# A change to a kernel

A Trainium2 kernel in raw Bass. Each change is traced through the code before it is run; then its result is given, and at the end why.

## The inputs

From the reference program:

~~~python
kernel_name = 'mk_gnn_preln_d1_gnn_r8_b86b4c'
_drawn_inputs = setup_inputs
def setup_inputs(seed: int=0):
    np.random.seed(seed)
    _w = jnp.asarray
    def _rec_inputs():
        import jax
        import jax.numpy as jnp
        _gk = jax.random.key(seed)
        x = -0.000202 + 1 * jax.random.normal(jax.random.fold_in(_gk, 1), (12500, 64), jnp.float32)
        src = jax.random.randint(jax.random.fold_in(_gk, 2), (400000,), 0, 12500, jnp.int32)
        dst = jax.random.randint(jax.random.fold_in(_gk, 3), (400000,), 0, 12500, jnp.int32)
        _o = jnp.argsort(dst, stable=True)
        src = src[_o]
        dst = dst[_o]
        return (x, src, dst)
    x, src, dst = _rec_inputs()
    def _L0_gnn_setup():
        import jax, jax.numpy as jnp
        import numpy as np
        N = 12500
        E = 150000
        D = 64
        L = 3
        key = jax.random.key(seed)
        ks = jax.random.split(key, 8)
        s = 1.0 / np.float32(np.sqrt(D))
        x = jax.random.normal(ks[0], (N, D), jnp.float32)
        edge_index = jax.random.randint(ks[1], (2, E), 0, N, dtype=jnp.int32)
        W1 = jax.random.normal(ks[2], (L, D, D), jnp.float32) * s
        b1 = jnp.zeros((L, D), jnp.float32)
        W2 = jax.random.normal(ks[3], (L, D, D), jnp.float32) * s
        b2 = jnp.zeros((L, D), jnp.float32)
        Wf = jax.random.normal(ks[4], (D, D), jnp.float32) * s
        bf = jnp.zeros((D,), jnp.float32)
        return {'x': x, 'edge_index': edge_index, 'W1': W1, 'b1': b1, 'W2': W2, 'b2': b2, 'Wf': Wf, 'bf': bf}
    _L0_gnn_all = _L0_gnn_setup()
    _L0_gnn_in = {k: v for k, v in _L0_gnn_all.items() if k in ('W1', 'b1', 'W2', 'b2', 'Wf', 'bf')}
    del _L0_gnn_all
    return {'x': x, 'src': src, 'dst': dst, 'L0_gnn_W1': _L0_gnn_in['W1'], 'L0_gnn_b1': _L0_gnn_in['b1'], 'L0_gnn_W2': _L0_gnn_in['W2'], 'L0_gnn_b2': _L0_gnn_in['b2'], 'L0_gnn_Wf': _L0_gnn_in['Wf'], 'L0_gnn_bf': _L0_gnn_in['bf']}
def setup_inputs(seed=0):
    import zlib
    import numpy as np
    out = dict(_drawn_inputs(seed))
    spreads = {'L0_gnn_b1': (0.0, 0.1), 'L0_gnn_b2': (0.0, 0.1), 'L0_gnn_bf': (0.0, 2.0)}
    factors = {'x': 119.276}
    for name, (base, spread) in spreads.items():
        noise = np.random.default_rng([zlib.crc32(name.encode()), seed]).standard_normal(out[name].shape)
        drawn = base * np.exp(spread * noise) if base else spread * noise
        out[name] = jnp.asarray(drawn.astype(out[name].dtype))
    for name, factor in factors.items():
        out[name] = (out[name] * factor).astype(out[name].dtype)
    return out
~~~

## The kernel

This version passes the check below. Parts that the changes do not touch are left out, as marked.

~~~python
from contextlib import ExitStack
import numpy as np
import concourse.bass as bass
from concourse import mybir
from concourse.alu_op_type import AluOpType as ALU
F32, F16, F8 = mybir.dt.float32, mybir.dt.float16, mybir.dt.float8e4
I32, U16, U8 = mybir.dt.int32, mybir.dt.uint16, mybir.dt.uint8
ACT = mybir.ActivationFunctionType
AX = mybir.AxisListType
ds = bass.ds
P = 128
N, D, L, E = 12500, 64, 3, 400000
KT = -(-N // P)
NP = KT * P
TAIL = N - (KT - 1) * P
GN = 4
HALF = NP // 2
HALF_T = KT // 2
HI = P // GN
LO = HALF // HI
TG = P // GN
MAIN, OVER = 128, 64
WIN = MAIN + OVER
GRAN = 16
ROWS = E // GRAN
FAN = 32
TOP = -(-ROWS // FAN)
LAST_START = ROWS - WIN // GRAN
WT = -(-KT * TG // P)
PAIRS = TG // 2
TRIO = 3
WAVE = 4
MAINS = 2 * WAVE
WKEYS = WAVE * TRIO
BATCH = 2
KINDS = 3
KEYS = KINDS * PAIRS * TRIO
NIBBLE = 16
COUNT_UNIT = 2.0 ** -9
LO_BITS = 9
PK = 100
PC = E // PK
ROUND = 12582912.0
BIG = 1 << 24
HOTS = 4
PSLOTS = 3
BUILD = KT // 2
TB = PAIRS // BATCH
IB = 2 * TB
TW = PAIRS // WAVE
IW = 2 * TW
WB = WAVE // BATCH
KEEP_LAG = 2
WITH = LO + 2
NB = 448
SBB = 4
SBC = NB * SBB
SBH = SBC // 2
SBT = SBC // P
SB = NP // SBC
CK = 7
CH = KT // CK
RING = 4
WIDE = 2
SLOT_LOADS = [len(range(s, CH, RING)) for s in range(RING)]
ORDER = [c for c in range(CH) if c % SB < SB - 1] + [SB - 1, CH - 1]
EARLY = CH - 2
EARLY_PEAKS = 2 * (SB - 1)
SCALED = 2.0 ** 10
SCALED_LIMIT = 2.0 ** 15
EPS = 1e-5
LN_SUM_TO_MEAN = 1.0 / D
def gnn_kernel(nc, x, src, dst, W1, b1, W2, b2, Wf, bf, out):
    ctx = ExitStack()
    with ctx:
        def sb(name, shape, dt):
            return ctx.enter_context(nc.sbuf_tensor(name, shape, dt))
        def sem(name):
            return ctx.enter_context(nc.semaphore(name))
        def scratch(name, shape, dt):
            return nc.dram_tensor(name, shape, dt, kind="Internal").ap()
# ... lines 82 to 90 left out
        hT = sb("hT", [P, NP], F32)
        msg = sb("msg", [P, KT, D], F32)
        parts = sb("parts", [P, KT, P], F16)
# ... lines 94 to 101 left out
        ident16 = sb("ident16", [P, P], F16)
        ones = sb("ones", [P, P], F32)
        ones16 = sb("ones16", [P, 2], F16)
        iota = sb("iota", [P, LO], F16)
        node_i = sb("node_i", [P, WT], I32)
        node = sb("node", [P, WT], F32)
        node_hi = sb("node_hi", [P, WT], F32)
        cnt = sb("cnt", [P, WT], F32)
        row = sb("row", [P, WT], F32)
        row_i = sb("row_i", [P, WT], I32)
# ... lines 112 to 119 left out
        ARENA = 95232
        arena = sb("arena", [P, ARENA], U8)
        def view(at, shape, dt, rows=P):
            size = {F32: 4, I32: 4, F16: 2, U8: 1}[dt]
            n = size * int(np.prod(shape))
            assert at % 4 == 0 and at + n <= ARENA
            v = arena[0:rows, at:at + n].bitcast(dt)
            if len(shape) == 2:
                v = v.rearrange("p (a b) -> p a b", a=shape[0])
            if len(shape) == 3:
                v = v.rearrange("p (a b c) -> p a b c", a=shape[0], b=shape[1])
            return v, at + n
        dst_t, at = view(0, [PC], I32, PK)
        src_t, at = view(at, [PC], I32, PK)
        pa, at = view(at, [PC], F32, PK)
        pb, at = view(at, [PC], F32, PK)
        pc, at = view(at, [PC], I32, PK)
        firsts, at = view(at, [ROWS // PK], I32, PK)
        first_i, at = view(at, [TOP], I32, 1)
        first_f, at = view(at, [TOP], F32, 1)
        keys, at = view(0, [4 * WT, KEYS], F16)
        win, end = view(at, [WT, WIN], I32)
        win_row, end = view(end, [WT, WIN], I32)
        win_rowf = win_row.bitcast(F32)
        fan, end = view(end, [WT, FAN], I32)
        fan_f, _ = view(at, [WT, FAN], F32)
        compare, _ = view(at, [TOP], F32)
        col_key, end = view(ARENA - 2 * KINDS * WT * 2 * P, [WT, 2 * P], F16)
        row_key, end = view(end, [WT, 2 * P], F16)
        weight, end = view(end, [WT, 2 * P], F16)
        assert end <= ARENA
        hot_c, at = view(at, [HOTS, WKEYS, WITH], F16)
        hot_r, at = view(at, [HOTS, WKEYS, P], F16)
        stage, at = view(at, [2 * TG, LO], U8)
        key_now = sb("key_now", [P, 2, KEYS, 2], F16)
# ... lines 155 to 157 left out
        row_edges, _ = view(ARENA - 2 * BUILD * IB * 2 * BATCH, [BUILD * IB, 2 * BATCH], F16)
        ring, at = view(0, [RING, CK * SBH], U8)
        spread, at = view(at, [WIDE, 2, CK * SBH], U8)
        zP, at = view(at, [SBC], F32)
        U, at = view(at, [SBC], F32, D)
        hN, at = view(at, [SBC], F32, D)
        V, at = view(at, [SBC], F32, D)
        x_t, at = view(at, [SBT, D], F32)
        out_t, at = view(at, [SBT, D], F32)
        tile_h, at = view(0, [D], F32)
        tile_agg, at = view(at, [D], F32)
        tile_x, at = view(at, [D], F32)
        tile_z, at = view(at, [D], F32)
        tile_hn, at = view(at, [D], F32)
        tile_m, at = view(at, [D], F32)
        zT_g, at = view(at, [P], F32, D)
        uT_g, at = view(at, [P], F32, D)
        hT_g, at = view(at, [P], F32, D)
        vT_g, at = view(at, [P], F32, D)
        e_dst, at = view(at, [1], I32)
        e_src, at = view(at, [1], I32)
        e_to, at = view(at, [1], I32)
        e_srcf, at = view(at, [1], F32)
        e_seen, at = view(at, [1], F32)
        e_msg, at = view(at, [D], F32)
        e_agg, at = view(at, [D], F32)
        e_diag, at = view(at, [P], F32)
        e_same, at = view(at, [P], F32)
        e_before, at = view(at, [P], F32)
        below, at = view(at, [P], F32)
        ps = ctx.enter_context(nc.psum_tensor("ps", [P, 8, 512], F32))
        s = {n: sem(n) for n in (
            "dst_loaded", "src_loaded", "x_loaded", "weights_loaded", "constants_made", "pad_made", "x_padded",
            "firsts_made", "firsts_stored", "tops_loaded", "tops_cast", "tops_spread",
            "packed_made", "packed_stored", "rows_found", "fans_gathered", "starts_found", "windows_gathered",
            "vector_chain", "variance_made", "root_made", "h0_made", "h0_stored", "h0_turned", "h0_kept", "h_zeroed",
            "keys_made", "keys_turned", "keys_kept", "keys_copied", "overs_copied", "rows_made", "hots_made", "overs_weighted", "inverses_made", "batch_multiplied", "batch_kept",
            "counts_stored_0", "counts_stored_1",
            "h_copied", "hidden0_done", "hidden0_kept", "message0_done", "message_kept",
            "peak_found", "peak_made", "peak_shared", "scale_made", "upper_made", "parts_made",
# ... lines 198 to 202 left out
            "tensor", "scalar", "vector", "loaded", "stored", "zeros_made", "agg_cleared", "below_made")}
        es = [{n: sem(f"edges_{n}_{l}") for n in (
            "dst_loaded", "src_loaded", "messages", "sums", "vector", "tensor", "added")} for l in range(L)]
        counts_loaded = [sem(f"counts_loaded_{r}") for r in range(RING)]
        counts_stored = [s["counts_stored_0"], s["counts_stored_1"]]
        chain = [0]
        def link(ins, eng):
            chain[0] += 1
            ins.then_inc(s["vector_chain"], 1)
            eng.wait_ge(s["vector_chain"], chain[0])
        passed = {e: sem(f"waits_passed_{e}") for e in ("sync", "scalar", "tensor", "gpsimd")}
        def wait_alone(eng, semaphore, value):
            eng.wait_ge(semaphore, value)
            if not isinstance(value, int):
                eng.sem_inc(passed[{"SP": "sync", "Activation": "scalar", "PE": "tensor", "Pool": "gpsimd"}[eng.engine.name]], 1)
        TILE_SIGNALS = {"tensor": [3] + [6] * (L - 1) + [4], "scalar": [2] + [4] * (L - 1) + [3],
                        "vector": [2] + [3] * (L - 1) + [3], "loaded": [16] + [32] * (L - 1) + [48],
                        "stored": [16] + [32] * (L - 1) + [16]}
        EDGE_CHUNKS = E // P
        def tiles_before(kind, l, t):
            each = TILE_SIGNALS[kind]
            return t * each[l + 1] + KT * sum(each[:l + 1])
        def general(eng, tile, edges):
            eng.wait_ge(s["verdict"], 1)
            fine = eng.value_load(good_i[0:1, 0:1], min_val=0, max_val=1)
            with eng.If(fine < 1):
                for l in range(-1, L):
                    if tile is not None:
                        with eng.Fori(0, KT - 1) as i:
                            tile(l, i)
                        tile(l, KT - 1)
                    if edges is not None and l < L - 1:
                        edges(l + 1)
        block = ctx.enter_context(nc.Block())
        @block.sync
        def _(sp):
            sp.dma_start(dst_t, dst.rearrange("(p c) -> p c", p=PK)).then_inc(s["dst_loaded"], 16)
            sp.dma_start(src_t, src.rearrange("(p c) -> p c", p=PK)).then_inc(s["src_loaded"], 16)
            weights = [(W1s[0:D], W1.rearrange("l k m -> k l m")), (W1s[D:P], W1.rearrange("l k m -> k l m")),
                       (W2s[:], W2.rearrange("l k m -> k l m")), (Wfs[:], Wf), (b1s[:], b1.rearrange("l d -> d l")),
# ... lines 243 to 259 left out
            sp.wait_ge(s["h0_made"], 1)
            sp.dma_start(h0_dram.rearrange("(k p) d -> p k d", p=P), msg[:]).then_inc(s["h0_stored"], 16)
            with sp.Fori(0, BUILD) as i:
                for u in range(2):
                    wait_alone(sp, s["batch_kept"], i * IB + (u + 1) * TB)
                    sp.dma_start(counts_dram[ds(i * 2 + u, 1)].rearrange("k g p n -> p (k g) n"),
                                 stage[:, u * TG:(u + 1) * TG, :]).then_inc(counts_stored[u], 16)
            sp.wait_ge(counts_stored[0], 16 * BUILD)
            sp.wait_ge(counts_stored[1], 16 * BUILD)
            def load_stretch(sbase, l, first):
                g = sbase + l * SB
                for c in range(CH):
                    r = c % RING
# ... lines 273 to 327 left out
            def edges(l):
                sp.wait_ge(gs["stored"], tiles_before("stored", l, 0))
                sp.wait_ge(gs["zeros_made"], 1)
                sp.dma_start(agg_dram.rearrange("(k p) d -> p k d", p=P), msg[:]).then_inc(gs["agg_cleared"], 16)
                sp.wait_ge(gs["agg_cleared"], 16 * (l + 1))
                with sp.Fori(0, EDGE_CHUNKS) as c:
                    sp.dma_start(e_dst, dst[ds(c * P, P)].unsqueeze(1)).then_inc(es[l]["dst_loaded"], 16)
                    sp.dma_start(e_src, src[ds(c * P, P)].unsqueeze(1)).then_inc(es[l]["src_loaded"], 16)
                    wait_alone(sp, es[l]["added"], c * 16 + 16)
            general(sp, tile, edges)
        @block.gpsimd
        def _(pool):
            nc.gpsimd.memset(msg[:, KT - 1, :], 0.0).then_inc(s["x_padded"], 1)
            pool.wait_ge(s["x_padded"], 1)
            pool.dma_start(msg[:, 0:KT - 1, :], x[0:(KT - 1) * P, :].rearrange("(k p) d -> p k d", p=P)).then_inc(
                s["x_loaded"], 16)
            pool.dma_start(msg[0:TAIL, KT - 1, :], x[(KT - 1) * P:N, :]).then_inc(s["x_loaded"], 16)
            nc.gpsimd.memset(pad_i[:], BIG).then_inc(s["pad_made"], 1)
            nc.gpsimd.memset(ones16[:], 1.0).then_inc(s["constants_made"], 1)
            nc.gpsimd.memset(ones[:], 1.0).then_inc(s["constants_made"], 1)
            nc.gpsimd.iota(iota[:], pattern=[[1, LO]], base=0, channel_multiplier=0,
                           allow_small_or_imprecise_dtypes=True).then_inc(s["constants_made"], 1)
            nc.gpsimd.iota(node_i[:], pattern=[[GN * P, WT]], base=0, channel_multiplier=GN).then_inc(
                s["constants_made"], 1)
            pool.wait_ge(s["constants_made"], 4)
            nc.gpsimd.affine_select(out=ident[:], in_=ones[:], compare_op=ALU.is_equal, fill=0.0, base=0,
                                    pattern=[[-1, P]], channel_multiplier=1).then_inc(s["constants_made"], 1)
            pool.wait_ge(s["constants_made"], 5)
            nc.gpsimd.tensor_copy(ident16[:], ident[:]).then_inc(s["constants_made"], 1)
            pool.wait_ge(s["constants_made"], 6)
            nc.gpsimd.memset(hT[D:P, :], 0.0).then_inc(s["h_zeroed"], 1)
            pool.wait_ge(s["h_zeroed"], 1)
            pool.wait_ge(s["rows_found"], 1)
            pool.wait_ge(s["firsts_stored"], 32)
            for t in range(WT):
                pool.indirect_dma_start(fan[:, t, :], None, firsts_dram.rearrange("(r f) -> r f", f=FAN),
                                        bass.IndirectOffsetOnAxis(ap=row_i[:, t:t + 1], axis=0)).then_inc(
                    s["fans_gathered"], 16)
            pool.wait_ge(s["starts_found"], 1)
            pool.wait_ge(s["packed_stored"], 16)
            for t in range(WT):
                pool.indirect_dma_start(win[:, t, :], None, packed_dram.rearrange("(r f) -> r f", f=GRAN),
                                        bass.IndirectOffsetOnAxis(ap=start_i[:, t:t + 1], axis=0)).then_inc(
                    s["windows_gathered"], 16)
            pool.wait_ge(s["h0_kept"], -(-KT // 4))
            pool.wait_ge(s["keys_kept"], WT)
            def copy_keys(i, u, first):
                if not first:
                    pool.wait_ge(s["hots_made"], ((i - 1) * 2 + u + 1) * TW)
                tile_keys = keys[:, ds(i * 2 + u, 1), :].rearrange("p a k -> p (a k)")
                nc.gpsimd.tensor_copy(key_now[:, u, :, :], tile_keys.unsqueeze(2).to_broadcast([P, KEYS, 2])).then_inc(
                    s["keys_copied"], 1)
                if not first:
                    pool.wait_ge(s["overs_weighted"], ((i - 1) * 2 + u + 1) * TB)
                weights = tile_keys[:, 2 * PAIRS * TRIO:].rearrange("p (b c) -> p b c", c=WKEYS)[:, :, MAINS:WKEYS]
                nc.gpsimd.tensor_copy(over_weight[:, u, :, :], weights).then_inc(s["overs_copied"], 1)
            def prepare(i, first):
                if not first:
                    pool.wait_ge(s["hidden0_done"], i)
                nc.gpsimd.tensor_copy(hS[:], hT[0:D, ds(i * 2 * P, 2 * P)]).then_inc(s["h_copied"], 1)
                for q in range(IW):
                    u, slot = q // TW, q % HOTS
                    if q % TW == 0:
                        wait_alone(pool, s["keys_copied"], i * 2 + u + 1)
                    if not first or q >= HOTS:
                        wait_alone(pool, s["batch_multiplied"], i * IB + (q - HOTS + 1) * WB)
# ... lines 394 to 422 left out
            def edges(l):
                if l == 0:
                    nc.gpsimd.affine_select(out=below, in_=ones[:], compare_op=ALU.is_gt, fill=0.0, base=0,
                                            pattern=[[-1, P]], channel_multiplier=1).then_inc(gs["below_made"], 1)
                with pool.Fori(0, EDGE_CHUNKS) as c:
                    wait_alone(pool, es[l]["dst_loaded"], c * 16 + 16)
                    pool.indirect_dma_start(e_msg, None, m_dram, bass.IndirectOffsetOnAxis(ap=e_dst, axis=0)).then_inc(
                        es[l]["messages"], 16)
                    wait_alone(pool, es[l]["src_loaded"], c * 16 + 16)
                    pool.indirect_dma_start(e_agg, None, agg_dram, bass.IndirectOffsetOnAxis(ap=e_src, axis=0)).then_inc(
                        es[l]["sums"], 16)
                    wait_alone(pool, es[l]["vector"], c * 7 + 7)
                    pool.indirect_dma_start(agg_dram, bass.IndirectOffsetOnAxis(ap=e_to, axis=0), e_agg, None,
                                            bounds_check=NP - 1, oob_is_err=False).then_inc(es[l]["added"], 16)
            general(pool, None, edges)
        @block.vector
        def _(dve):
            v = nc.vector
            dve.wait_ge(s["dst_loaded"], 16)
            v.tensor_copy(firsts, dst_t.rearrange("p (c g) -> p c g", g=GRAN)[:, :, 0]).then_inc(s["firsts_made"], 1)
            dve.wait_ge(s["src_loaded"], 16)
            link(v.tensor_scalar(pa, src_t, 1.0 / LO, -0.5 + 1.0 / 1024, ALU.mult, ALU.add), dve)
            link(v.tensor_scalar(pb, pa, ROUND, ROUND, ALU.add, ALU.subtract), dve)
            link(v.scalar_tensor_tensor(pc, pb, -float(LO), src_t, ALU.mult, ALU.add), dve)
            link(v.tensor_scalar(pa, src_t, float(HALF), HI - 0.5, ALU.is_ge, ALU.mult), dve)
            link(v.tensor_tensor(pb, pb, pa, ALU.subtract), dve)
            link(v.scalar_tensor_tensor(pa, dst_t, float(HI), pb, ALU.mult, ALU.add), dve)
            link(v.tensor_scalar(dst_t, pa, float(1 << LO_BITS), None, ALU.mult), dve)
            v.tensor_tensor(pc, dst_t, pc, ALU.bitwise_or).then_inc(s["packed_made"], 1)
            dve.wait_ge(s["constants_made"], 4)
            link(v.tensor_copy(node[:], node_i[:]), dve)
            link(v.tensor_scalar(node_hi[:], node[:], float(HI), None, ALU.mult), dve)
            dve.wait_ge(s["tops_loaded"], 16)
            v.tensor_copy(first_f, first_i).then_inc(s["tops_cast"], 1)
            dve.wait_ge(s["tops_spread"], 1)
            dve.wait_ge(s["packed_stored"], 16)
            half = TOP // 2
            tops = ps[:, 0:2, 0:half]
            comp = compare.rearrange("p (a b) -> p a b", a=2)
            for t in range(WT):
                link(v.tensor_scalar(comp, tops, node[:, t:t + 1], None, ALU.is_lt), dve)
                link(v.tensor_reduce(cnt[:, t:t + 1], comp, AX.XY, ALU.add), dve)
            link(v.tensor_scalar(row[:], cnt[:], -1.0, 0.0, ALU.add, ALU.max), dve)
            v.tensor_copy(row_i[:], row[:]).then_inc(s["rows_found"], 1)
            dve.wait_ge(s["x_loaded"], 32)
            sq = parts[:].rearrange("p k c -> p (k c)").bitcast(F32).rearrange("p (k d) -> p k d", d=D)
            mean, var, inv, tmp = (stat[:, j, :] for j in range(4))
            def wide(a):
                return a.unsqueeze(2).to_broadcast([P, KT, D])
            link(v.tensor_reduce(mean, msg[:], AX.X, ALU.add), dve)
            link(v.tensor_scalar(mean, mean, LN_SUM_TO_MEAN, None, ALU.mult), dve)
            link(v.tensor_tensor(msg[:], msg[:], wide(mean), ALU.subtract), dve)
            link(v.tensor_tensor(sq, msg[:], msg[:], ALU.mult), dve)
            link(v.tensor_reduce(var, sq, AX.X, ALU.add), dve)
            v.tensor_scalar(var, var, LN_SUM_TO_MEAN, EPS, ALU.mult, ALU.add).then_inc(s["variance_made"], 1)
            dve.wait_ge(s["root_made"], 1)
            link(v.reciprocal(inv, inv), dve)
            link(v.tensor_tensor(tmp, inv, inv, ALU.mult), dve)
            link(v.tensor_tensor(tmp, tmp, var, ALU.mult), dve)
            link(v.tensor_scalar(tmp, tmp, -0.5, 1.5, ALU.mult, ALU.add), dve)
            link(v.tensor_tensor(inv, inv, tmp, ALU.mult), dve)
            v.scalar_tensor_tensor(msg[:], msg[:], 0.0, wide(inv), ALU.max, ALU.mult).then_inc(s["h0_made"], 1)
            dve.wait_ge(s["fans_gathered"], 16 * WT)
            nodes = node[:].unsqueeze(2).to_broadcast([P, WT, FAN])
            link(v.tensor_tensor(fan_f, fan, nodes, ALU.is_lt), dve)
            link(v.tensor_reduce(cnt[:], fan_f, AX.X, ALU.add), dve)
            link(v.tensor_scalar(cnt[:], cnt[:], -1.0, 0.0, ALU.add, ALU.max), dve)
            link(v.scalar_tensor_tensor(row[:], row[:], float(FAN), cnt[:], ALU.mult, ALU.add), dve)
            v.tensor_scalar(start_i[:], row[:], float(LAST_START), None, ALU.min).then_inc(s["starts_found"], 1)
            dve.wait_ge(s["windows_gathered"], 16 * WT)
            link(v.tensor_scalar(win_row, win, LO_BITS, None, ALU.arith_shift_right), dve)
            link(v.tensor_scalar(win, win, (1 << LO_BITS) - 1, None, ALU.bitwise_and), dve)
            link(v.tensor_tensor(win_rowf, win_row, node_hi[:].unsqueeze(2).to_broadcast([P, WT, WIN]),
                                 ALU.subtract), dve)
            link(v.tensor_scalar(row_key[:, :, 0:WIN], win_rowf, float(P), -1.0, ALU.min, ALU.max), dve)
            link(v.tensor_scalar(win_rowf, win, float(1 << (LO_BITS - 1)), NIBBLE - 1.0, ALU.is_ge, ALU.mult), dve)
            link(v.tensor_scalar(weight[:, :, 0:WIN], win_rowf, 1.0, None, ALU.add), dve)
            link(v.tensor_scalar(win, win, (1 << (LO_BITS - 1)) - 1, None, ALU.bitwise_and), dve)
            link(v.tensor_copy(col_key[:, :, 0:WIN], win), dve)
            for key in (row_key, weight):
                link(v.tensor_copy(key[:, :, WIN:2 * P], key[:, :, MAIN:WIN]), dve)
            v.tensor_copy(col_key[:, :, WIN:2 * P], col_key[:, :, MAIN:WIN]).then_inc(s["keys_made"], 1)
            for t in range(WT):
                dve.wait_ge(s["keys_turned"], t + 1)
                bank = ps[:, 4 + t % 4, :].bitcast(F16).rearrange("p (a g) -> p a g", a=8)
                to = keys[:, 4 * t:4 * t + 4, :]
                for j in range(KINDS):
                    kind = to[:, :, j * PAIRS * TRIO:(j + 1) * PAIRS * TRIO].rearrange("p k (b c) -> p k b c", c=WKEYS)
                    v.tensor_copy(kind[:, :, :, 0:MAINS],
                                  bank[:, 2 * j, :].rearrange("p (k b c) -> p k b c", k=4, c=MAINS))
                    over = bank[:, 2 * j + 1, :].rearrange("p (k b pair two) -> p k b pair two", k=4, pair=WAVE, two=2)
                    v.tensor_copy(kind[0:OVER, :, :, MAINS:WKEYS], over[0:OVER, :, :, :, 0])
                    last = v.tensor_copy(kind[OVER:P, :, :, MAINS:WKEYS], over[OVER:P, :, :, :, 1])
                last.then_inc(s["keys_kept"], 1)
            dve.wait_ge(s["keys_kept"], WT)
            def hot_tile(i, first):
                def compare_keys(out, width, key):
                    v_shape = [P, WKEYS, width // 2, 2]
                    return v.tensor_tensor(
                        out.rearrange("p c (m two) -> p c m two", two=2),
                        iota[:, 0:width].rearrange("p (m two) -> p m two", two=2).unsqueeze(1).to_broadcast(v_shape),
                        key.unsqueeze(2).to_broadcast(v_shape), ALU.is_equal)
# ... lines 525 to 686 left out
            def edges(l):
                with dve.Fori(0, EDGE_CHUNKS) as c:
# ... lines 689 to 699 left out
                    dve.wait_ge(es[l]["vector"], c * 7 + 5)
                    v.scalar_tensor_tensor(e_to, e_seen, 65536.0, e_srcf, ALU.mult, ALU.add).then_inc(
                        es[l]["vector"], 1)
                    dve.wait_ge(es[l]["tensor"], c * 2 + 2)
                    dve.wait_ge(es[l]["sums"], c * 16 + 16)
                    v.tensor_tensor(e_agg, e_agg, ps[:, 7, 0:D], ALU.add).then_inc(es[l]["vector"], 1)
            general(dve, tile, edges)
        @block.scalar
        def _(act):
            a = nc.scalar
            act.wait_ge(s["variance_made"], 1)
            a.activation(stat[:, 2, :], stat[:, 1, :], ACT.Sqrt).then_inc(s["root_made"], 1)
            for n in range(-(-KT // 4)):
                w = min(4, KT - 4 * n) * P
                act.wait_ge(s["h0_turned"], n + 1)
                last = a.copy(hT[0:D, n * 4 * P:n * 4 * P + w], ps[0:D, 2 + n % 2, 0:w])
                last.then_inc(s["h0_kept"], 1)
            act.wait_ge(s["weights_loaded"], 16 * 8)
            def weight_overs(i, q):
                slot = q // WB % HOTS
                if q % TB == 0:
                    wait_alone(act, s["overs_copied"], i * 2 + q // TB + 1)
                if q % WB == 0:
                    wait_alone(act, s["rows_made"], i * IW + q // WB + 1)
                for n in range(q % WB * BATCH, (q % WB + 1) * BATCH):
                    rows = hot_r[:, slot, MAINS + n, :]
                    last = a.activation(rows, rows, ACT.Copy, scale=over_weight[:, q // TB, q // WB % TW, n:n + 1])
                last.then_inc(s["overs_weighted"], 1)
# ... lines 728 to 801 left out
            def tile(l, i):
                pe_before = tiles_before("tensor", l, i)
                relu, plain = ACT.Relu, ACT.Identity
                act.wait_ge(gs["tensor"], pe_before + 1)
                a.copy(zT_g, ps[0:D, 0, 0:P]).then_inc(gs["scalar"], 1)
                if l >= 0:
                    act.wait_ge(gs["tensor"], pe_before + 2)
                    a.activation(uT_g, ps[0:D, 1, 0:P], relu, bias=b1s[:, l:l + 1]).then_inc(gs["scalar"], 1)
                    act.wait_ge(gs["tensor"], pe_before + 3)
                    a.activation(hT_g, ps[0:D, 2, 0:P], plain, bias=b2s[:, l:l + 1]).then_inc(gs["scalar"], 1)
                if l < L - 1:
                    act.wait_ge(gs["tensor"], pe_before + (2 if l == -1 else 5))
                    a.activation(vT_g, ps[0:D, 4, 0:P], relu, bias=b1s[:, l + 1:l + 2]).then_inc(gs["scalar"], 1)
            general(act, tile, None)
        @block.tensor
        def _(pe):
            t = nc.tensor
            pe.wait_ge(s["constants_made"], 6)
            pe.wait_ge(s["tops_cast"], 1)
            half = TOP // 2
            for j in range(2):
                last = t.matmul(ps[:, j, 0:half], ones[0:1, :], first_f[:, j * half:(j + 1) * half], start=True, stop=True)
            last.then_inc(s["tops_spread"], 1)
            pe.wait_ge(s["h0_made"], 1)
            for n in range(-(-KT // 4)):
                if n >= 2:
                    pe.wait_ge(s["h0_kept"], n - 1)
                for j in range(min(4, KT - 4 * n)):
                    last = t.transpose(ps[0:D, 2 + n % 2, j * P:(j + 1) * P], msg[:, 4 * n + j, :], ident[:])
                last.then_inc(s["h0_turned"], 1)
            pe.wait_ge(s["keys_made"], 1)
            for n in range(WT):
                if n >= 4:
                    pe.wait_ge(s["keys_kept"], n - 3)
                bank = ps[:, 4 + n % 4, :].bitcast(F16).rearrange("p (a g) -> p a g", a=8)
                for j, key in enumerate((row_key, col_key, weight)):
                    for k in range(2):
                        last = t.transpose(bank[:, 2 * j + k, :], key[:, n, k * P:(k + 1) * P], ident16[:])
                last.then_inc(s["keys_turned"], 1)
            pe.wait_ge(s["weights_loaded"], 16 * 8)
            pe.wait_ge(s["h0_kept"], -(-KT // 4))
            pe.wait_ge(s["keys_kept"], WT)
            def multiply_tile(i, first):
                for q in range(IB):
                    hot, slot = q // WB % HOTS, q % PSLOTS
                    if q % WB == 0:
                        wait_alone(pe, s["hots_made"], i * IW + q // WB + 1)
                        wait_alone(pe, s["inverses_made"], i * IW + q // WB + 1)
                    wait_alone(pe, s["overs_weighted"], i * IB + q + 1)
                    if q >= PSLOTS:
                        wait_alone(pe, s["batch_kept"], i * IB + q - PSLOTS + 1)
                    elif not first:
                        before = max(k for k in range(IB) if k % PSLOTS == slot)
# ... lines 855 to 964 left out
            def edges(l):
                with pe.Fori(0, EDGE_CHUNKS) as c:
                    wait_alone(pe, es[l]["vector"], c * 7 + 2)
                    t.matmul(ps[:, 6, 0:P], ones[:], e_diag, start=True, stop=True).then_inc(es[l]["tensor"], 1)
                    wait_alone(pe, es[l]["vector"], c * 7 + 3)
                    wait_alone(pe, es[l]["messages"], c * 16 + 16)
                    t.matmul(ps[:, 7, 0:D], e_same, e_msg, start=True, stop=True).then_inc(es[l]["tensor"], 1)
            general(pe, tile, edges)
_INS = ["x", "src", "dst", "L0_gnn_W1", "L0_gnn_b1", "L0_gnn_W2", "L0_gnn_b2", "L0_gnn_Wf", "L0_gnn_bf"]
def kernel(**inputs):
# ... lines 975 to 980 left out
    for name in _INS:
        a = _np.ascontiguousarray(inputs[name])
        arrays[f"in_{name}_dram"] = a
        args.append(nc.dram_tensor(f"in_{name}_dram", a.shape, _mybir.dt.from_np(a.dtype), kind="ExternalInput").ap())
    args.append(nc.dram_tensor("out_dram", (N, D), _mybir.dt.float32, kind="ExternalOutput").ap())
# ... lines 986 to 989 left out
~~~

## The check

Each version is built for the chip and then run in the instruction-level simulator with its race detector on. The run must end, and the outputs must be finite and agree with the reference within bounds. A version can fail by a data race, a semaphore race, a deadlock, NaN or inf, wrong values, a read of memory that it has not written, or a refusal by the build. The simulator fills memory that was never written with NaN and refuses most reads of bytes that still belong to an earlier tile. The race detector takes semaphore waits and drains, with what follows from them, as order. Queue order serves between TensorE's matmuls and transposes, except in the row-tile case below; on another engine it does not order a compute instruction's write after an earlier compute instruction's read, whatever the distance. It also counts as data races, when nothing orders them, two engines on one PSUM bank and 32-partition quadrant, reads included; two matmuls from different row tiles of one tiling mode into one bank and quadrant; and two Pool instructions in which different Q7 cores both read or both write the same 16 partitions, the cores being counted from each operand's start partition. A wait on an engine's compute instruction covers its earlier compute instructions. Most reads of SBUF or PSUM bytes last written under another tensor's name are refused, padding included.

## Change 1, to the kernel above

~~~diff
--- before.py
+++ after.py
@@ -23,10 +23,11 @@
 WIN = MAIN + OVER
 GRAN = 16
 ROWS = E // GRAN
-FAN = 32
+FAN = 128
 TOP = -(-ROWS // FAN)
 LAST_START = ROWS - WIN // GRAN
 WT = -(-KT * TG // P)
+KG = 5
 PAIRS = TG // 2
 TRIO = 3
 WAVE = 4
@@ -137,13 +138,13 @@
         firsts, at = view(at, [ROWS // PK], I32, PK)
         first_i, at = view(at, [TOP], I32, 1)
         first_f, at = view(at, [TOP], F32, 1)
-        keys, at = view(0, [4 * WT, KEYS], F16)
+        keys, at = view(0, [KINDS, 4 * WT, KEYS // KINDS], F16)
         win, end = view(at, [WT, WIN], I32)
         win_row, end = view(end, [WT, WIN], I32)
         win_rowf = win_row.bitcast(F32)
-        fan, end = view(end, [WT, FAN], I32)
-        fan_f, _ = view(at, [WT, FAN], F32)
-        compare, _ = view(at, [TOP], F32)
+        fan = hT[:, 0:WT * FAN].bitcast(I32).rearrange("p (t f) -> p t f", f=FAN)
+        compare = hT[:, 0:WT * TOP].rearrange("p (t f) -> p t f", f=TOP)
+        compare_fan = hT[:, WT * FAN:2 * WT * FAN].rearrange("p (t f) -> p t f", f=FAN)
         col_key, end = view(ARENA - 2 * KINDS * WT * 2 * P, [WT, 2 * P], F16)
         row_key, end = view(end, [WT, 2 * P], F16)
         weight, end = view(end, [WT, 2 * P], F16)
@@ -189,9 +190,10 @@
         s = {n: sem(n) for n in (
             "dst_loaded", "src_loaded", "x_loaded", "weights_loaded", "constants_made", "pad_made", "x_padded",
             "firsts_made", "firsts_stored", "tops_loaded", "tops_cast", "tops_spread",
-            "packed_made", "packed_stored", "rows_found", "fans_gathered", "starts_found", "windows_gathered",
+            "packed_made", "packed_stored", "rows_found", "fans_gathered", "starts_found",
             "vector_chain", "variance_made", "root_made", "h0_made", "h0_stored", "h0_turned", "h0_kept", "h_zeroed",
-            "keys_made", "keys_turned", "keys_kept", "keys_copied", "overs_copied", "rows_made", "hots_made", "overs_weighted", "inverses_made", "batch_multiplied", "batch_kept",
+            "quotients_made", "x_centred", "squares_made", "columns_found", "columns_kept",
+            "keys_made", "keys_turned", "mains_kept", "overs_kept", "keys_copied", "overs_copied", "rows_made", "hots_made", "overs_weighted", "inverses_made", "batch_multiplied", "batch_kept",
             "counts_stored_0", "counts_stored_1",
             "h_copied", "hidden0_done", "hidden0_kept", "message0_done", "message_kept",
             "peak_found", "peak_made", "peak_shared", "scale_made", "upper_made", "parts_made",
@@ -203,6 +205,7 @@
             "tensor", "scalar", "vector", "loaded", "stored", "zeros_made", "agg_cleared", "below_made")}
         es = [{n: sem(f"edges_{n}_{l}") for n in (
             "dst_loaded", "src_loaded", "messages", "sums", "vector", "tensor", "added")} for l in range(L)]
+        windows_gathered = [sem(f"windows_gathered_{n}") for n in range(WT // KG)]
         counts_loaded = [sem(f"counts_loaded_{r}") for r in range(RING)]
         counts_stored = [s["counts_stored_0"], s["counts_stored_1"]]
         chain = [0]
@@ -233,6 +236,10 @@
                         tile(l, KT - 1)
                     if edges is not None and l < L - 1:
                         edges(l + 1)
+        def key_bank(n):
+            return ps[:, 4 + n % 4, 0:KINDS * P].bitcast(F16).rearrange("p (j two g) -> p j two g", two=2, g=P)
+        def key_rows(n):
+            return keys[:, :, 4 * n:4 * n + 4, :].rearrange("p j k (b c) -> p j (k b) c", c=WKEYS)
         block = ctx.enter_context(nc.Block())
         @block.sync
         def _(sp):
@@ -337,11 +344,6 @@
             general(sp, tile, edges)
         @block.gpsimd
         def _(pool):
-            nc.gpsimd.memset(msg[:, KT - 1, :], 0.0).then_inc(s["x_padded"], 1)
-            pool.wait_ge(s["x_padded"], 1)
-            pool.dma_start(msg[:, 0:KT - 1, :], x[0:(KT - 1) * P, :].rearrange("(k p) d -> p k d", p=P)).then_inc(
-                s["x_loaded"], 16)
-            pool.dma_start(msg[0:TAIL, KT - 1, :], x[(KT - 1) * P:N, :]).then_inc(s["x_loaded"], 16)
             nc.gpsimd.memset(pad_i[:], BIG).then_inc(s["pad_made"], 1)
             nc.gpsimd.memset(ones16[:], 1.0).then_inc(s["constants_made"], 1)
             nc.gpsimd.memset(ones[:], 1.0).then_inc(s["constants_made"], 1)
@@ -355,8 +357,12 @@
             pool.wait_ge(s["constants_made"], 5)
             nc.gpsimd.tensor_copy(ident16[:], ident[:]).then_inc(s["constants_made"], 1)
             pool.wait_ge(s["constants_made"], 6)
-            nc.gpsimd.memset(hT[D:P, :], 0.0).then_inc(s["h_zeroed"], 1)
-            pool.wait_ge(s["h_zeroed"], 1)
+            pool.wait_ge(s["tops_loaded"], 16)
+            nc.gpsimd.memset(msg[:, KT - 1, :], 0.0).then_inc(s["x_padded"], 1)
+            pool.wait_ge(s["x_padded"], 1)
+            pool.dma_start(msg[:, 0:KT - 1, :], x[0:(KT - 1) * P, :].rearrange("(k p) d -> p k d", p=P)).then_inc(
+                s["x_loaded"], 16)
+            pool.dma_start(msg[0:TAIL, KT - 1, :], x[(KT - 1) * P:N, :]).then_inc(s["x_loaded"], 16)
             pool.wait_ge(s["rows_found"], 1)
             pool.wait_ge(s["firsts_stored"], 32)
             for t in range(WT):
@@ -368,18 +374,23 @@
             for t in range(WT):
                 pool.indirect_dma_start(win[:, t, :], None, packed_dram.rearrange("(r f) -> r f", f=GRAN),
                                         bass.IndirectOffsetOnAxis(ap=start_i[:, t:t + 1], axis=0)).then_inc(
-                    s["windows_gathered"], 16)
+                    windows_gathered[t // KG], 16)
+            nc.gpsimd.memset(hT[D:P, :], 0.0).then_inc(s["h_zeroed"], 1)
+            pool.wait_ge(s["h_zeroed"], 1)
             pool.wait_ge(s["h0_kept"], -(-KT // 4))
-            pool.wait_ge(s["keys_kept"], WT)
+            pool.wait_ge(s["mains_kept"], WT)
+            pool.wait_ge(s["overs_kept"], WT)
             def copy_keys(i, u, first):
                 if not first:
                     pool.wait_ge(s["hots_made"], ((i - 1) * 2 + u + 1) * TW)
-                tile_keys = keys[:, ds(i * 2 + u, 1), :].rearrange("p a k -> p (a k)")
-                nc.gpsimd.tensor_copy(key_now[:, u, :, :], tile_keys.unsqueeze(2).to_broadcast([P, KEYS, 2])).then_inc(
+                tile_keys = keys[:, :, ds(i * 2 + u, 1), :].rearrange("p j a k -> p j (a k)")
+                nc.gpsimd.tensor_copy(
+                    key_now[:, u, :, :].rearrange("p (j k) two -> p j k two", j=KINDS),
+                    tile_keys.unsqueeze(3).to_broadcast([P, KINDS, KEYS // KINDS, 2])).then_inc(
                     s["keys_copied"], 1)
                 if not first:
                     pool.wait_ge(s["overs_weighted"], ((i - 1) * 2 + u + 1) * TB)
-                weights = tile_keys[:, 2 * PAIRS * TRIO:].rearrange("p (b c) -> p b c", c=WKEYS)[:, :, MAINS:WKEYS]
+                weights = tile_keys[:, 2, :].rearrange("p (b c) -> p b c", c=WKEYS)[:, :, MAINS:WKEYS]
                 nc.gpsimd.tensor_copy(over_weight[:, u, :, :], weights).then_inc(s["overs_copied"], 1)
             def prepare(i, first):
                 if not first:
@@ -440,8 +451,19 @@
             v = nc.vector
             dve.wait_ge(s["dst_loaded"], 16)
             v.tensor_copy(firsts, dst_t.rearrange("p (c g) -> p c g", g=GRAN)[:, :, 0]).then_inc(s["firsts_made"], 1)
-            dve.wait_ge(s["src_loaded"], 16)
-            link(v.tensor_scalar(pa, src_t, 1.0 / LO, -0.5 + 1.0 / 1024, ALU.mult, ALU.add), dve)
+            dve.wait_ge(s["constants_made"], 4)
+            link(v.tensor_copy(node[:], node_i[:]), dve)
+            link(v.tensor_scalar(node_hi[:], node[:], float(HI), None, ALU.mult), dve)
+            dve.wait_ge(s["tops_loaded"], 16)
+            v.tensor_copy(first_f, first_i).then_inc(s["tops_cast"], 1)
+            dve.wait_ge(s["tops_spread"], 1)
+            shape = [P, WT, TOP]
+            link(v.tensor_tensor(compare, ps[:, 0, 0:TOP].unsqueeze(1).to_broadcast(shape),
+                                 node[:].unsqueeze(2).to_broadcast(shape), ALU.is_lt), dve)
+            link(v.tensor_reduce(cnt[:], compare, AX.X, ALU.add), dve)
+            link(v.tensor_scalar(row[:], cnt[:], -1.0, 0.0, ALU.add, ALU.max), dve)
+            v.tensor_copy(row_i[:], row[:]).then_inc(s["rows_found"], 1)
+            dve.wait_ge(s["quotients_made"], 1)
             link(v.tensor_scalar(pb, pa, ROUND, ROUND, ALU.add, ALU.subtract), dve)
             link(v.scalar_tensor_tensor(pc, pb, -float(LO), src_t, ALU.mult, ALU.add), dve)
             link(v.tensor_scalar(pa, src_t, float(HALF), HI - 0.5, ALU.is_ge, ALU.mult), dve)
@@ -449,21 +471,13 @@
             link(v.scalar_tensor_tensor(pa, dst_t, float(HI), pb, ALU.mult, ALU.add), dve)
             link(v.tensor_scalar(dst_t, pa, float(1 << LO_BITS), None, ALU.mult), dve)
             v.tensor_tensor(pc, dst_t, pc, ALU.bitwise_or).then_inc(s["packed_made"], 1)
-            dve.wait_ge(s["constants_made"], 4)
-            link(v.tensor_copy(node[:], node_i[:]), dve)
-            link(v.tensor_scalar(node_hi[:], node[:], float(HI), None, ALU.mult), dve)
-            dve.wait_ge(s["tops_loaded"], 16)
-            v.tensor_copy(first_f, first_i).then_inc(s["tops_cast"], 1)
-            dve.wait_ge(s["tops_spread"], 1)
-            dve.wait_ge(s["packed_stored"], 16)
-            half = TOP // 2
-            tops = ps[:, 0:2, 0:half]
-            comp = compare.rearrange("p (a b) -> p a b", a=2)
-            for t in range(WT):
-                link(v.tensor_scalar(comp, tops, node[:, t:t + 1], None, ALU.is_lt), dve)
-                link(v.tensor_reduce(cnt[:, t:t + 1], comp, AX.XY, ALU.add), dve)
-            link(v.tensor_scalar(row[:], cnt[:], -1.0, 0.0, ALU.add, ALU.max), dve)
-            v.tensor_copy(row_i[:], row[:]).then_inc(s["rows_found"], 1)
+            dve.wait_ge(s["fans_gathered"], 16 * WT)
+            nodes = node[:].unsqueeze(2).to_broadcast([P, WT, FAN])
+            link(v.tensor_tensor(compare_fan, fan, nodes, ALU.is_lt), dve)
+            link(v.tensor_reduce(cnt[:], compare_fan, AX.X, ALU.add), dve)
+            link(v.tensor_scalar(cnt[:], cnt[:], -1.0, 0.0, ALU.add, ALU.max), dve)
+            link(v.scalar_tensor_tensor(row[:], row[:], float(FAN), cnt[:], ALU.mult, ALU.add), dve)
+            v.tensor_scalar(start_i[:], row[:], float(LAST_START), None, ALU.min).then_inc(s["starts_found"], 1)
             dve.wait_ge(s["x_loaded"], 32)
             sq = parts[:].rearrange("p k c -> p (k c)").bitcast(F32).rearrange("p (k d) -> p k d", d=D)
             mean, var, inv, tmp = (stat[:, j, :] for j in range(4))
@@ -471,8 +485,8 @@
                 return a.unsqueeze(2).to_broadcast([P, KT, D])
             link(v.tensor_reduce(mean, msg[:], AX.X, ALU.add), dve)
             link(v.tensor_scalar(mean, mean, LN_SUM_TO_MEAN, None, ALU.mult), dve)
-            link(v.tensor_tensor(msg[:], msg[:], wide(mean), ALU.subtract), dve)
-            link(v.tensor_tensor(sq, msg[:], msg[:], ALU.mult), dve)
+            v.tensor_tensor(msg[:], msg[:], wide(mean), ALU.subtract).then_inc(s["x_centred"], 1)
+            dve.wait_ge(s["squares_made"], 1)
             link(v.tensor_reduce(var, sq, AX.X, ALU.add), dve)
             v.tensor_scalar(var, var, LN_SUM_TO_MEAN, EPS, ALU.mult, ALU.add).then_inc(s["variance_made"], 1)
             dve.wait_ge(s["root_made"], 1)
@@ -482,39 +496,34 @@
             link(v.tensor_scalar(tmp, tmp, -0.5, 1.5, ALU.mult, ALU.add), dve)
             link(v.tensor_tensor(inv, inv, tmp, ALU.mult), dve)
             v.scalar_tensor_tensor(msg[:], msg[:], 0.0, wide(inv), ALU.max, ALU.mult).then_inc(s["h0_made"], 1)
-            dve.wait_ge(s["fans_gathered"], 16 * WT)
-            nodes = node[:].unsqueeze(2).to_broadcast([P, WT, FAN])
-            link(v.tensor_tensor(fan_f, fan, nodes, ALU.is_lt), dve)
-            link(v.tensor_reduce(cnt[:], fan_f, AX.X, ALU.add), dve)
-            link(v.tensor_scalar(cnt[:], cnt[:], -1.0, 0.0, ALU.add, ALU.max), dve)
-            link(v.scalar_tensor_tensor(row[:], row[:], float(FAN), cnt[:], ALU.mult, ALU.add), dve)
-            v.tensor_scalar(start_i[:], row[:], float(LAST_START), None, ALU.min).then_inc(s["starts_found"], 1)
-            dve.wait_ge(s["windows_gathered"], 16 * WT)
-            link(v.tensor_scalar(win_row, win, LO_BITS, None, ALU.arith_shift_right), dve)
-            link(v.tensor_scalar(win, win, (1 << LO_BITS) - 1, None, ALU.bitwise_and), dve)
-            link(v.tensor_tensor(win_rowf, win_row, node_hi[:].unsqueeze(2).to_broadcast([P, WT, WIN]),
-                                 ALU.subtract), dve)
-            link(v.tensor_scalar(row_key[:, :, 0:WIN], win_rowf, float(P), -1.0, ALU.min, ALU.max), dve)
-            link(v.tensor_scalar(win_rowf, win, float(1 << (LO_BITS - 1)), NIBBLE - 1.0, ALU.is_ge, ALU.mult), dve)
-            link(v.tensor_scalar(weight[:, :, 0:WIN], win_rowf, 1.0, None, ALU.add), dve)
-            link(v.tensor_scalar(win, win, (1 << (LO_BITS - 1)) - 1, None, ALU.bitwise_and), dve)
-            link(v.tensor_copy(col_key[:, :, 0:WIN], win), dve)
-            for key in (row_key, weight):
-                link(v.tensor_copy(key[:, :, WIN:2 * P], key[:, :, MAIN:WIN]), dve)
-            v.tensor_copy(col_key[:, :, WIN:2 * P], col_key[:, :, MAIN:WIN]).then_inc(s["keys_made"], 1)
-            for t in range(WT):
-                dve.wait_ge(s["keys_turned"], t + 1)
-                bank = ps[:, 4 + t % 4, :].bitcast(F16).rearrange("p (a g) -> p a g", a=8)
-                to = keys[:, 4 * t:4 * t + 4, :]
-                for j in range(KINDS):
-                    kind = to[:, :, j * PAIRS * TRIO:(j + 1) * PAIRS * TRIO].rearrange("p k (b c) -> p k b c", c=WKEYS)
-                    v.tensor_copy(kind[:, :, :, 0:MAINS],
-                                  bank[:, 2 * j, :].rearrange("p (k b c) -> p k b c", k=4, c=MAINS))
-                    over = bank[:, 2 * j + 1, :].rearrange("p (k b pair two) -> p k b pair two", k=4, pair=WAVE, two=2)
-                    v.tensor_copy(kind[0:OVER, :, :, MAINS:WKEYS], over[0:OVER, :, :, :, 0])
-                    last = v.tensor_copy(kind[OVER:P, :, :, MAINS:WKEYS], over[OVER:P, :, :, :, 1])
-                last.then_inc(s["keys_kept"], 1)
-            dve.wait_ge(s["keys_kept"], WT)
+            def make_keys(n):
+                t = slice(n * KG, (n + 1) * KG)
+                dve.wait_ge(windows_gathered[n], 16 * KG)
+                link(v.tensor_scalar(win_row[:, t, :], win[:, t, :], LO_BITS, None, ALU.arith_shift_right), dve)
+                link(v.tensor_scalar(win[:, t, :], win[:, t, :], (1 << LO_BITS) - 1, None, ALU.bitwise_and), dve)
+                v.tensor_scalar(weight[:, t, 0:WIN], win[:, t, :], float(1 << (LO_BITS - 1)), NIBBLE - 1.0, ALU.is_ge,
+                                ALU.mult)
+                link(v.tensor_tensor(win_rowf[:, t, :], win_row[:, t, :],
+                                     node_hi[:, t].unsqueeze(2).to_broadcast([P, KG, WIN]), ALU.subtract), dve)
+                v.tensor_scalar(win[:, t, :], win[:, t, :], (1 << (LO_BITS - 1)) - 1, None, ALU.bitwise_and).then_inc(
+                    s["columns_found"], 1)
+                link(v.tensor_scalar(weight[:, t, 0:WIN], weight[:, t, 0:WIN], 1.0, None, ALU.add), dve)
+                link(v.tensor_scalar(row_key[:, t, 0:WIN], win_rowf[:, t, :], float(P), -1.0, ALU.min, ALU.max), dve)
+                v.tensor_copy(row_key[:, t, WIN:2 * P], row_key[:, t, MAIN:WIN])
+                v.tensor_copy(weight[:, t, WIN:2 * P], weight[:, t, MAIN:WIN]).then_inc(s["keys_made"], 1)
+            def keep_overs(n):
+                dve.wait_ge(s["keys_turned"], n + 1)
+                over = key_bank(n)[:, :, 1, :].rearrange("p j (b pair two) -> p j b pair two", pair=WAVE, two=2)
+                to = key_rows(n)[:, :, :, MAINS:WKEYS]
+                v.tensor_copy(to[0:OVER], over[0:OVER, :, :, :, 0])
+                v.tensor_copy(to[OVER:P], over[OVER:P, :, :, :, 1]).then_inc(s["overs_kept"], 1)
+            for n in range(WT // KG):
+                make_keys(n)
+                for m in range((n - 1) * KG if n else 0, n * KG):
+                    keep_overs(m)
+            for m in range(WT - KG, WT):
+                keep_overs(m)
+            dve.wait_ge(s["overs_kept"], WT)
             def hot_tile(i, first):
                 def compare_keys(out, width, key):
                     v_shape = [P, WKEYS, width // 2, 2]
@@ -707,13 +716,32 @@
         @block.scalar
         def _(act):
             a = nc.scalar
+            act.wait_ge(s["src_loaded"], 16)
+            a.activation(pa, src_t, ACT.Copy, scale=1.0 / LO, bias=-0.5 + 1.0 / 1024).then_inc(s["quotients_made"], 1)
+            act.wait_ge(s["x_centred"], 1)
+            a.activation(parts[:].rearrange("p k c -> p (k c)").bitcast(F32).rearrange("p (k d) -> p k d", d=D), msg[:],
+                         ACT.Square).then_inc(s["squares_made"], 1)
             act.wait_ge(s["variance_made"], 1)
             a.activation(stat[:, 2, :], stat[:, 1, :], ACT.Sqrt).then_inc(s["root_made"], 1)
-            for n in range(-(-KT // 4)):
+            def keep_mains(n):
+                act.wait_ge(s["keys_turned"], n + 1)
+                a.copy(key_rows(n)[:, :, :, 0:MAINS],
+                       key_bank(n)[:, :, 0, :].rearrange("p j (b c) -> p j b c", c=MAINS)).then_inc(s["mains_kept"], 1)
+            turns = -(-KT // 4)
+            for n in range(turns):
                 w = min(4, KT - 4 * n) * P
                 act.wait_ge(s["h0_turned"], n + 1)
-                last = a.copy(hT[0:D, n * 4 * P:n * 4 * P + w], ps[0:D, 2 + n % 2, 0:w])
-                last.then_inc(s["h0_kept"], 1)
+                a.copy(hT[0:D, n * 4 * P:n * 4 * P + w], ps[0:D, 2 + n % 2, 0:w]).then_inc(s["h0_kept"], 1)
+                if n % KG == 1:
+                    m = n // KG
+                    t = slice(m * KG, (m + 1) * KG)
+                    act.wait_ge(s["columns_found"], m + 1)
+                    a.copy(col_key[:, t, 0:WIN], win[:, t, :])
+                    a.copy(col_key[:, t, WIN:2 * P], win[:, t, MAIN:WIN]).then_inc(s["columns_kept"], 1)
+                if n >= KG:
+                    keep_mains(n - KG)
+            for n in range(turns - KG, WT):
+                keep_mains(n)
             act.wait_ge(s["weights_loaded"], 16 * 8)
             def weight_overs(i, q):
                 slot = q // WB % HOTS
@@ -818,29 +846,33 @@
             t = nc.tensor
             pe.wait_ge(s["constants_made"], 6)
             pe.wait_ge(s["tops_cast"], 1)
-            half = TOP // 2
-            for j in range(2):
-                last = t.matmul(ps[:, j, 0:half], ones[0:1, :], first_f[:, j * half:(j + 1) * half], start=True, stop=True)
-            last.then_inc(s["tops_spread"], 1)
+            t.matmul(ps[:, 0, 0:TOP], ones[0:1, :], first_f, start=True, stop=True).then_inc(s["tops_spread"], 1)
             pe.wait_ge(s["h0_made"], 1)
-            for n in range(-(-KT // 4)):
+            turns = -(-KT // 4)
+            def turn_keys(n):
+                pe.wait_ge(s["keys_made"], n // KG + 1)
+                pe.wait_ge(s["columns_kept"], n // KG + 1)
+                if n >= 4:
+                    pe.wait_ge(s["mains_kept"], n - 3)
+                    pe.wait_ge(s["overs_kept"], n - 3)
+                for j, key in enumerate((row_key, col_key, weight)):
+                    for k in range(2):
+                        last = t.transpose(key_bank(n)[:, j, k, :], key[:, n, k * P:(k + 1) * P], ident16[:])
+                last.then_inc(s["keys_turned"], 1)
+            for n in range(turns):
                 if n >= 2:
                     pe.wait_ge(s["h0_kept"], n - 1)
                 for j in range(min(4, KT - 4 * n)):
                     last = t.transpose(ps[0:D, 2 + n % 2, j * P:(j + 1) * P], msg[:, 4 * n + j, :], ident[:])
                 last.then_inc(s["h0_turned"], 1)
-            pe.wait_ge(s["keys_made"], 1)
-            for n in range(WT):
-                if n >= 4:
-                    pe.wait_ge(s["keys_kept"], n - 3)
-                bank = ps[:, 4 + n % 4, :].bitcast(F16).rearrange("p (a g) -> p a g", a=8)
-                for j, key in enumerate((row_key, col_key, weight)):
-                    for k in range(2):
-                        last = t.transpose(bank[:, 2 * j + k, :], key[:, n, k * P:(k + 1) * P], ident16[:])
-                last.then_inc(s["keys_turned"], 1)
+                if n >= KG:
+                    turn_keys(n - KG)
+            for n in range(turns - KG, WT):
+                turn_keys(n)
             pe.wait_ge(s["weights_loaded"], 16 * 8)
             pe.wait_ge(s["h0_kept"], -(-KT // 4))
-            pe.wait_ge(s["keys_kept"], WT)
+            pe.wait_ge(s["mains_kept"], WT)
+            pe.wait_ge(s["overs_kept"], WT)
             def multiply_tile(i, first):
                 for q in range(IB):
                     hot, slot = q // WB % HOTS, q % PSLOTS
~~~

### Trace

**Step 1. The diff, hunk by hunk.**
- Constants: `FAN` 32 to 128, `KG = 5` new. TOP = ceil(25000/128) = 196 and WT = 25.
- Views: `keys` becomes [3, 100, 48] F16. `fan`, `compare` and `compare_fan` move into `hT`.
- Semaphores: `windows_gathered` becomes a list of five. `keys_kept` splits into `mains_kept` and `overs_kept`. `quotients_made`, `x_centred`, `squares_made`, `columns_found` and `columns_kept` are new.
- Helpers `key_bank(n)` (PSUM bank 4 + n%4) and `key_rows(n)`.
- Pool: the x load moves after `tops_loaded`, the `hT[D:P]` memset moves after the window gathers, and `copy_keys` is reshaped.
- Vector: node search first, then packing, fans and the norm. Key making runs in five groups through `make_keys` and `keep_overs`.
- Scalar: takes the quotient, the squares, the `col_key` copies and `keep_mains`.
- Tensor: one tops matmul into bank 0, and `turn_keys` is interleaved with the h0 transposes.

**Step 2. Arena bytes.** The packing buffers take 5 × 16000 = 80000, `firsts` 1000, `first_i` and `first_f` 784 each, ending at 82568.
KEYS = 3·16·3 = 144, so `keys` fills 0..28800.
`win` holds 25·192·4 = 19200 bytes, at 28800..48000, and `win_row` is at 48000..67200.
`col_key` starts at 95232 − 38400 = 56832 and ends at 69632. `row_key` runs to 82432 and `weight` to 95232, so the assert holds exactly.
`win_row` and `col_key` share 56832..67200. The old code wrote `col_key` only after every linked read of `win_rowf`. The question left for step 6 is whether the grouped code keeps that.

**Step 3. The views in `hT`.** `compare` takes 25·196 = 4900 columns, `fan` 0..3200 and `compare_fan` 3200..6400, all below NP = 12544.
`compare` is fully reduced through `link` before `rows_found`. Pool waits for `rows_found` before the fan gather, so the overwrite is ordered.
Vector waits `fans_gathered` 400 before it reads `fan`. The memset of `hT[D:P]` follows Pool's `starts_found` wait, which covers the compares. Scalar's writes to `hT[0:D]` follow `h0_turned`, which follows `h0_made`. These accesses are ordered.

**Step 4. Start of the kernel.** Scalar reads `src_t` after `src_loaded` 16 and writes `pa`; Vector waits `quotients_made`. The divisor LO is 196, and the 1/1024 offset is smaller than the spacing 1/196, so rounding keeps its margin.
The tops matmul writes 196 columns of bank 0, within 512. The compare has one PSUM input, the other being `node` in SBUF.
The removed Vector wait on `packed_stored` guarded, through `rows_found`, Pool's gather into the old `fan`, which lay in the arena over `pc`. Now `win` and `win_row` are first written after Pool's `starts_found` and `packed_stored` waits, and Vector reaches them through `windows_gathered[n]`. The `firsts` store is covered by Pool's `firsts_stored` wait. The size of `pad_i` and its store lie in omitted lines.

**Step 5. Norm.** `x_centred` orders Scalar's Square after the subtraction; `squares_made` orders the reduction after it. That closes both directions on `msg` and `parts`.

**Step 6. `win_row` against `col_key` by group.** One `win_row` tile is 768 bytes, one `col_key` tile 512.

| group | win_row | col_key |
|---|---|---|
| 0 | 48000..51840 | 56832..59392 |
| 1 | 51840..55680 | 59392..61952 |
| 2 | 55680..59520 | 61952..64512 |
| 3 | 59520..63360 | 64512..67072 |
| 4 | 63360..67200 | 67072..69632 |

Group 0 of `col_key` lies under group 2 of `win_row`. `make_keys(2)` comes after `keep_overs(4)`, which waits `keys_turned` 5, so the PE has read tiles 0..4. That pair is safe.

Group 1 of `col_key` shares 59392..59520 with group 2 of `win_row`. Scalar writes it at its n = 6. PE reaches `turn_keys(4)` at n = 9 after `h0_kept` 8, that is Scalar's n = 7, so the column copy precedes `keys_turned` 5.
Vector then runs `win_row[:, t, :]` for tiles 10..14, overwriting the first 64 F16 elements of `col_key` tile 5. Its reader is `turn_keys(5)` at PE n = 10, which waits `keys_made` 2, `columns_kept` 2, `mains_kept` 2 and `overs_kept` 2.
None of those orders the read before `make_keys(2)`, and Vector's only nearby waits are `keys_turned` 5 and `windows_gathered[2]`. The read and the write are unordered.

Group 2 is worse: `col_key` tiles 10 to 12 (61952 up to 63360) lie under `win_row` group 3. `make_keys(3)` starts once `keys_turned` reaches 10, while `turn_keys(10)` at PE n = 15 is still to read them. Group 3 repeats it against `win_row` group 4.

**Step 7. PSUM readers of one bank.** For n = 0, `keep_mains(0)` does `act.wait_ge(s["keys_turned"], n + 1)` and reads `key_bank(0)[:, :, 0, :]`. `keep_overs(0)` does `dve.wait_ge(s["keys_turned"], n + 1)` and reads `key_bank(0)[:, :, 1, :]`.
Both are in bank 4, all four quadrants. Does one wait for the other? Scalar waits nothing from Vector between them: its next `columns_found` wait, for 2, is at n = 6, after `keep_mains(0)` at n = 5, and Vector signalled it before `keep_overs(0)`. Vector waits only `keys_turned`, and `windows_gathered` later.
The Trainium skill's page on PSUM says Scalar and Vector reads of one bank and quadrant collide even at disjoint columns. The previous version had Vector alone read these banks. This recurs for all 25 tiles.

**Step 8. Inside `make_keys`.** The first `weight` write is unlinked, but the following linked subtraction on the same engine covers it and its read of `win`. The in-place mask of `win` therefore comes after that read. The add on `weight` and the clamp into `row_key` are linked before the final copies. `columns_found` orders Scalar's reads of `win`. These hold.

**Step 9. Hang.** `turn_keys(9)` at PE n = 14 needs `mains_kept` 6 (Scalar n = 10) and `overs_kept` 6 (Vector after `make_keys(2)`). Both are reachable.
`turn_keys(10)` needs `columns_kept` 3, from Scalar n = 11, which needs `make_keys(2)`, which needs `keys_turned` 5 from PE n = 9. No cycle appears. The last group is kept after the loop, bringing both counters to 25.

**Step 10. Reshaped key copy.** `key_now` viewed as [P, 3, 48, 2] matches the broadcast of `tile_keys`, and index 2 picks the weights as the old offset 96 did. `key_rows(n)` gives [P, 3, 16, 12], with mains 8 and overs 4, matching the bank's 128 columns. Operands are F16 reads of PSUM into SBUF, which is legal. `hot_tile` is partly omitted; its slices of `key_now` keep the same flat order.

**Step 11. Weighing.** Two faults of one kind stand. Scalar and Vector both read banks 4..7 with only a shared PE signal before them. Vector overwrites `col_key` bytes that the PE has yet to transpose. The PSUM pair is met first, at tile 0, and is unordered on every schedule; the arena overlap begins at `make_keys(2)` and could also corrupt values. Nothing earlier in the printed code points to a build refusal or a hang. The forecast is a data race.

Verdict before the run: it fails with a data race (chance of passing: 3 in 100).

### Result

The version failed with a data race.

~~~text
PsumBankConflict: PSUM bank conflict (core 0): DVE READ(ps) and the earlier Activation READ(ps) both use PSUM bank 4, partitions 0-31, and nothing orders them: the earlier instruction is Activation instruction #12 and engine DVE is only synchronized with Activation instructions through #9.
Prior Instruction I-3165 : ACT TensorCopy wait:S[keys_turned]>=1 out=[dt.float16@arena_set:[[47616, 128], [4800, 3], [12, 16], [1, 8]]] in=[dt.float16@ps_set+4096:[[8192, 128], [256, 3], [1, 128]]]  update:S[mains_kept]++1
Current Instruction I-1352 : DVE TensorCopy wait:S[keys_turned]>=1 out=[dt.float16@arena_set+8:[[47616, 64], [4800, 3], [12, 16], [1, 4]]] in=[dt.float16@ps_set+4224:[[8192, 64], [256, 3], [2, 64]]] 
~~~

## Trying a fix

Step 7 found it: in bank 4, partitions 0-31, DVE's `keep_overs(0)` read and Activation's #12, `keep_mains(0)`, share only `keys_turned` 1; DVE knows Activation through #9. `keep_overs` needs `mains_kept`. Step 6's `win_row` overlap needs separate storage, since another wait could deadlock.

~~~diff
--- before.py
+++ after.py
@@ -141,5 +141,6 @@
         keys, at = view(0, [KINDS, 4 * WT, KEYS // KINDS], F16)
         win, end = view(at, [WT, WIN], I32)
-        win_row, end = view(end, [WT, WIN], I32)
+        win_row = parts[:].rearrange("p k c -> p (k c)").bitcast(I32)[:, 0:WT * WIN].rearrange(
+            "p (t f) -> p t f", f=WIN)
         win_rowf = win_row.bitcast(F32)
         fan = hT[:, 0:WT * FAN].bitcast(I32).rearrange("p (t f) -> p t f", f=FAN)
@@ -513,4 +514,5 @@
                 v.tensor_copy(weight[:, t, WIN:2 * P], weight[:, t, MAIN:WIN]).then_inc(s["keys_made"], 1)
             def keep_overs(n):
+                dve.wait_ge(s["mains_kept"], n + 1)
                 dve.wait_ge(s["keys_turned"], n + 1)
                 over = key_bank(n)[:, :, 1, :].rearrange("p j (b pair two) -> p j b pair two", pair=WAVE, two=2)
~~~

Scalar's read of each bank now precedes Vector's, and PE's `overs_kept` wait orders Vector before the bank's reuse. `columns_found` for a group precedes the `keep_overs` calls that need it, so no cycle appears. `win_row` takes 19200 of the 25088 bytes of `parts`, after the squares are reduced, and leaves `col_key` alone. Left are uses of `parts` or `pad_i` in omitted lines, and any race hidden by the first one. Chance of passing: 84 in 100.

The patched version failed with a data race.

~~~text
RaceCondition: Single-core race (core 0)
WRITE(arena) without proper synchronization with prior op READ(arena) which is Pool instruction #706, but this WRITE is only synchronized with Pool instructions through #705. The current op is SDMA packets on HWDGE queue of SP (qSPDynamicHW) engines 0,1,2,3,4,5,6,7,8,9,10,11,12,13,14,15 (#114 on engine 0).
Prior Instruction I-1063 :  PL TensorCopy out=[dt.float16@key_now_set+288:[[576, 128], [1, 288]]] in=[dt.float16@arena_set:R[Pool_tmp_1070][[47616, 128], [4800, 3], [1, 48], [0, 2]]]  update:S[keys_copied]++1
Current Instruction I-102 :  SP DMACopy out=[dt.uint8@arena_set+6272:[[95232, 128], [896, 7], [1, 896]]] in=[dt.uint8@counts_dram_set+5619712:[[6272, 128], [802816, 7], [1, 896]]] queue=qSPDynamicHW mode=Copy oob_is_err=True cce_op=AluOpType.bypass single_packet=False ant_dge_precooked=True  update:S[counts_loaded_1]+=16
~~~

### A second try, on top of the first

Both first faults are gone; another one they hid now shows. SP's load of ring slot 1 writes arena bytes 6272 to 12544, while Pool #706, the second half's `key_now` copy, is covered only through #705. Copies for tiles up to 97 reach SP through `rows_made`, `overs_weighted`, `batch_kept` and `counts_stored`, so #706 is likely a look-ahead copy of tile 99, issued in omitted lines. The tile-major `keys` held that tile at 28512, above the ring's end at 25088. Change 1's `[KINDS, 4 * WT, KEYS // KINDS]` puts it also at 9504 and 19104. SP must wait for Pool's last copies before it loads. The count is 2 * (BUILD + 1) = 100. A wait on `overs_copied` covers both copies and keeps the layout.

~~~diff
--- before.py
+++ after.py
@@ -275,4 +275,5 @@
             sp.wait_ge(counts_stored[0], 16 * BUILD)
             sp.wait_ge(counts_stored[1], 16 * BUILD)
+            sp.wait_ge(s["overs_copied"], 2 * (BUILD + 1))
             def load_stretch(sbase, l, first):
                 g = sbase + l * SB
~~~

The last `overs_copied` increment follows #706 on Pool, so the ring loads come after every read of `keys`. Its own waits, `hots_made` and `overs_weighted` for the final tile, are met by work that does not need these loads. The risk is the count: 100 rests on a look-ahead in omitted lines, and a total of 98 would leave SP waiting for ever. The message's stop at #705 supports the look-ahead. Chance of passing: 82 in 100.

The patched version passed the check.

The pass confirms that `overs_copied` reaches 100, which the second try guessed from left-out lines. No message named the `win_row` overlap; its move is argued, not tested alone (nor run on a chip). The patch cures the faults, giving up the overlap of both readers on one tile. `keep_overs` keeps a redundant `keys_turned` wait, and `keys_copied` at 100 would cover the `key_now` copy. "At 28512" is the old place; kind 2 now lies at 28704.

## Why change 1 failed

The rule that decides the first fault is stated by the check and by the Trainium skill's PSUM page: two engines on one bank and quadrant collide, reads and disjoint columns included. In the kernel before the change Vector alone read the turned keys from these banks.

A chip would be harmed too when the reads overlap, which one shared signal makes likely (not run). The skill's measurements of overlapping reads show a PSUM_COLLISION error and mostly wrong data.

The second fault falls under another rule: a DMA that overwrites bytes must be ordered after every engine's earlier read of them, even a read whose result is likely never used. Whether the copy in #706 is used rests on left-out lines; if it is not, this race alone would leave the outputs on a chip right, and the last wait matters only to the check. `counts_stored` orders SP only after Pool's work up to the last instruction that the stored counts depend on. Before the change the last key tile's place above the ring made that enough.

The trace in hindsight. Step 7 decided the first fault and holds, but the "Two faults" of step 11 undercounts. `col_key` group 4 starts at 67072, below the old end of `win_row` group 4 at 67200. Scalar may write it once `columns_found` reaches 5, while Vector's later clamp into `row_key` still has to read `win_rowf` there, and nothing orders the two.

The recount of step 6 holds. `col_key` tiles 10 to 12 can be overwritten before `turn_keys(10)`, since `make_keys(3)` has then waited only for `keys_turned` 10. Neither of these `win_row` faults was shown by a run. The patched version lacks both, because `win_row` lies in `parts`.

Steps 2 and 10 checked the size and index order of `keys`, but not which later view lies over each tile. That was the ring race, which showed once the bank conflict was gone.

The result settles that the checker counts reads against reads here. Steps 4 and 10 left the size of `pad_i`, its store and part of `hot_tile` open, because those lines are left out.

To carry over. When the evacuation of one PSUM tile is split between Scalar and Vector, check that their slices lie in different banks or quadrants, or that one read waits for the other; a shared wait on the TensorE signal orders neither. When a batched pass over overlapping views is cut into groups, recount which later group's writes land on bytes still to be read. When a buffer's layout is reordered, recount which later views its last-read tiles now lie under.
